# A change to a kernel

A Trainium2 kernel in raw Bass for eight cores. Each change is traced through the code before it is run; then its result is given, and at the end why.

## The inputs

From the reference program:

~~~python
kernel_name = 'mk_recurrent_d1_jaxref_2048_3093e5'
def setup_inputs(seed: int = 0):
    np.random.seed(seed)
    _w = jnp.asarray
    def _L0_attn_setup():
        import jax, jax.numpy as jnp
        import numpy as np
        D_MODEL = 2048
        N_STATE = 256
        RANK = 64
        LEVELS = int(np.log2(N_STATE))
        B, S = (4, 4096)
        def _apply_butterfly(state, A_factors):
            b, s, n = state.shape
            x = state.reshape((b, s) + (2,) * LEVELS)
            for lvl in range(LEVELS):
                ax = 2 + lvl
                x = jnp.moveaxis(jnp.tensordot(x, A_factors[lvl], axes=[[ax], [0]]), -1, ax)
            return x.reshape(b, s, n)
        key = jax.random.key(seed)
        ks = jax.random.split(key, 7)
        u = jax.random.normal(ks[0], (B, S, D_MODEL), dtype=jnp.float32)
        A_factors = jax.random.normal(ks[1], (LEVELS, 2, 2), dtype=jnp.float32)
        A_factors = A_factors / jnp.linalg.norm(A_factors, axis=-1, keepdims=True)
        W_b_rank = jax.random.normal(ks[2], (D_MODEL, RANK), dtype=jnp.float32) * (1.0 / np.sqrt(D_MODEL))
        W_b_state = jax.random.normal(ks[3], (RANK, N_STATE), dtype=jnp.float32) * (1.0 / np.sqrt(RANK))
        W_c_rank = jax.random.normal(ks[4], (N_STATE, RANK), dtype=jnp.float32) * (1.0 / np.sqrt(N_STATE))
        W_c_model = jax.random.normal(ks[5], (RANK, D_MODEL), dtype=jnp.float32) * (1.0 / np.sqrt(RANK))
        D_vec = jax.random.normal(ks[6], (D_MODEL,), dtype=jnp.float32) * 0.02
        return {'u': u, 'A_factors': A_factors, 'W_b_rank': W_b_rank, 'W_b_state': W_b_state, 'W_c_rank': W_c_rank, 'W_c_model': W_c_model, 'D_vec': D_vec}
    _L0_attn_in = _L0_attn_setup()
    def _L0_ffn_setup():
        import jax, jax.numpy as jnp
        import numpy as np
        QMAX = 127.0
        QMIN = -128.0
        key = jax.random.key(seed)
        k1, k2, k3 = jax.random.split(key, 3)
        B, N, D, O = (4, 4096, 2048, 2048)
        x = jax.random.normal(k1, (B, N, D), dtype=jnp.float32)
        weight = jax.random.normal(k2, (O, D), dtype=jnp.float32)
        bias = jax.random.normal(k3, (O,), dtype=jnp.float32)
        return {'x': x, 'weight': weight, 'bias': bias}
    _L0_ffn_in = _L0_ffn_setup()
    _d = {
        "L0_attn_u": _L0_attn_in["u"],
        "L0_attn_A_factors": _L0_attn_in["A_factors"],
        "L0_attn_W_b_rank": _L0_attn_in["W_b_rank"],
        "L0_attn_W_b_state": _L0_attn_in["W_b_state"],
        "L0_attn_W_c_rank": _L0_attn_in["W_c_rank"],
        "L0_attn_W_c_model": _L0_attn_in["W_c_model"],
        "L0_attn_D_vec": _L0_attn_in["D_vec"],
        "L0_ffn_weight": _L0_ffn_in["weight"],
        "L0_ffn_bias": _L0_ffn_in["bias"],
    }
    _x0 = _d["L0_attn_u"]
    _d["L0_attn_u"] = jax.random.normal(jax.random.fold_in(jax.random.key(seed), 1), (8, 4096, 2048), dtype=_x0.dtype)
    del _x0
    return _d
~~~

## The kernel

This version passes the check below.

~~~python
import numpy as np
import concourse.bass as bass
import concourse.mybir as mybir
from concourse.bass_utils import run_bass_kernel_spmd
from contextlib import ExitStack
F32 = mybir.dt.float32
F16 = mybir.dt.float16
ALU = mybir.AluOpType
AX = mybir.AxisListType
ACT = mybir.ActivationFunctionType
C = 32
NT = 16
D = 2048
EPS = 1e-5
M32 = float(1.5 * 2.0 ** 23)
M16 = 1536.0
NU = 6
NX = 3
SR = 8
NS = 4
NM, VS, QM, PW, RP, XS, A2 = 0, 1, 2, 3, 5, 7, 8
def ring(i, n):
    return 16 * (i // n + 1)
def build():
    nc = bass.Bass("TRN2", target_bir_lowering=False,
                   detect_race_conditions=False)
    u_h = nc.dram_tensor("u", [C * 128, D], F32, kind="ExternalInput").ap()
    A_h = nc.dram_tensor("A", [8, 2, 2], F32, kind="ExternalInput").ap()
    wbr_h = nc.dram_tensor("Wbr", [D, 64], F32, kind="ExternalInput").ap()
    wbs_h = nc.dram_tensor("Wbs", [64, 256], F32, kind="ExternalInput").ap()
    wcr_h = nc.dram_tensor("Wcr", [256, 64], F32, kind="ExternalInput").ap()
    wcm_h = nc.dram_tensor("Wcm", [64, D], F32, kind="ExternalInput").ap()
    dv_h = nc.dram_tensor("Dv", [D], F32, kind="ExternalInput").ap()
    wff_h = nc.dram_tensor("Wff", [D, D], F32, kind="ExternalInput").ap()
    bias_h = nc.dram_tensor("bias", [D], F32, kind="ExternalInput").ap()
    out_h = nc.dram_tensor("out", [C * 128, D], F32, kind="ExternalOutput").ap()
    with ExitStack() as es:
        sb = lambda n, s, dt=F32: es.enter_context(nc.sbuf_tensor(n, s, dt))
        pes = ExitStack()
        stg = [pes.enter_context(nc.sbuf_tensor(f"stg{i}", [128, D], F32)) for i in range(NS)]
        wq = pes.enter_context(nc.sbuf_tensor("wq", [128, 2, D], F16))
        pes.close()
        y16 = sb("y16", [128, 2, D], F16)
        zs = sb("zs", [128, 2, D], F16)
        xn = sb("xn", [128, 2, D], F16)
        uB5 = sb("ub5", [128, D])
        uB4 = sb("ub4", [128, D])
        ub = [sb(f"ub{i}", [128, D]) for i in range(4)] + [uB4, uB5]
        wT = sb("wT", [128, NT, D], F16)
        drep = sb("drep", [128, D], F16)
        brep = sb("brep", [128, D], F16)
        q32 = sb("q32", [128, D])
        v16 = sb("v16", [128, 2, D], F16)
        xT = sb("xT", [128, NX, NT, 128], F16)
        wbr2 = sb("wbr2", [128, NT, 64], F16)
        wcm16 = sb("wcm16", [128, D], F16)
        z2sb = sb("z2sb", [128, 2, 128], F16)
        stats = sb("stats", [128, SR, 16])
        wstat = sb("wstat", [128, NT, 4])
        exn = sb("exn", [128, 2])
        cst = sb("cst", [128, 1])
        ones32 = sb("ones32", [128, 128])
        ones16 = sb("ones16", [1, 128], F16)
        ident = sb("ident", [128, 128])
        ident16 = sb("ident16", [128, 128], F16)
        abuf = sb("abuf", [1, 32])
        arep = sb("arep", [64, 32])
        wbsA = sb("wbsA", [64, 256])
        wbsB = sb("wbsB", [64, 256])
        wbsT = sb("wbsT", [128, 2, 64])
        wcrS = sb("wcrS", [128, 2, 64])
        wsm = sb("wsm", [64, 64])
        wbrS = sb("wbrS", [128, NT, 64])
        wbrT = sb("wbrT", [64, 4, 128])
        ffnps = es.enter_context(nc.psum_tensor("ffnps", [128, D], F32))
        pps = ExitStack()
        tps = pps.enter_context(nc.psum_tensor("tps", [128, 2, NT, 128], F16))
        pps.close()
        zps = es.enter_context(nc.psum_tensor("zps", [128, D], F32))
        sem = lambda n: es.enter_context(nc.semaphore(n))
        ab_ld = sem("ab_ld")
        sm_ld = sem("sm_ld")
        wbr_ld = sem("wbr_ld")
        wcm_ld = sem("wcm_ld")
        row_ld = sem("row_ld")
        w_ld = [sem(f"w_ld{i}") for i in range(NS)]
        u_ld = [sem(f"u_ld{i}") for i in range(NU)]
        x_tr = [sem(f"x_tr{i}") for i in range(NX)]
        o_st = [sem(f"o_st{i}") for i in range(NU)]
        o_last = sem("o_last")
        d_cst = sem("d_cst")
        d_bf = sem("d_bf")
        d_ws = sem("d_ws")
        d_wd = sem("d_wd")
        d_we = sem("d_we")
        d_qm = sem("d_qm")
        d_sm = sem("d_sm")
        d_v = sem("d_v")
        d_rnd = sem("d_rnd")
        d_t = sem("d_t")
        d_s = sem("d_s")
        d_y = sem("d_y")
        d_sg = sem("d_sg")
        d_out = sem("d_out")
        a_pre = sem("a_pre")
        a_wq = sem("a_wq")
        a_we = sem("a_we")
        a_sum = sem("a_sum")
        a_sq = sem("a_sq")
        a_xn = sem("a_xn")
        a_z2 = sem("a_z2")
        a_zs = sem("a_zs")
        a_silu = sem("a_silu")
        p_pre = sem("p_pre")
        p_wt = sem("p_wt")
        p_z2 = sem("p_z2")
        p_z3 = sem("p_z3")
        p_ffn = sem("p_ffn")
        g_iota = sem("g_iota")
        g_pow = sem("g_pow")
        block = es.enter_context(nc.Block())
        st = lambda c, k, n=1: stats[:, c % SR, k:k + n]
        L = C - 1
        PARTS = [(0, 1024), (1024, 1536), (1536, 2048)]
        @block.sync
        def _(sync):
            def uload(c):
                if c >= NU:
                    sync.wait_ge(o_st[c % NU], ring(c - NU, NU))
                sync.dma_start(out=ub[c % NU][:],
                               in_=u_h[c * 128:(c + 1) * 128, :]).then_inc(u_ld[c % NU], 16)
            def transpose(c):
                sync.wait_ge(d_v, c + 1)
                if c >= NX:
                    sync.wait_ge(p_ffn, 2 * (c - NX) + 2)
                sync.dma_start_transpose(out=xT[:, c % NX, :, :],
                                         in_=v16[:, c % 2, :]).then_inc(x_tr[c % NX], 16)
            uload(0)
            uload(1)
            transpose(0)
            transpose(1)
            uload(2)
            uload(3)
            for c in range(C):
                if c + 4 < C:
                    if c == 0:
                        sync.wait_ge(p_wt, NT)
                    if c == 1:
                        sync.wait_ge(a_wq, NT)
                    uload(c + 4)
                if c + 2 < C:
                    transpose(c + 2)
            for k, (lo, hi) in enumerate(PARTS):
                sync.wait_ge(d_out, L + k + 1)
                sync.dma_start(out=out_h[L * 128:C * 128, lo:hi],
                               in_=ub[L % NU][:, lo:hi]).then_inc(o_last, 16)
            for i in range(NU - 1):
                sync.wait_ge(o_st[(L - NU + 1 + i) % NU], ring(L - NU + 1 + i, NU))
            sync.wait_ge(o_last, 48)
        @block.scalar
        def _(scalar):
            scalar.preload_act_table(ACT.Silu)
            scalar.dma_start(out=abuf[:], in_=A_h.rearrange("a b c -> (a b c)").rearrange(
                "(a b) -> a b", a=1)).then_inc(ab_ld, 16)
            scalar.dma_start(out=wbsA[:], in_=wbs_h).then_inc(sm_ld, 16)
            scalar.dma_start(out=wcrS[:], in_=wcr_h.rearrange("(j p) n -> p j n", p=128)
                             ).then_inc(sm_ld, 16)
            scalar.dma_start(out=wbrS[:], in_=wbr_h.rearrange("(t p) n -> p t n", p=128)
                             ).then_inc(wbr_ld, 16)
            def evict(done, dst, src):
                scalar.wait_ge(p_pre, done)
                scalar.activation(out=dst, in_=src, func=ACT.Identity).then_inc(a_pre, 1)
            def quant(oc):
                scalar.wait_ge(d_ws, 3 * oc + 3)
                if oc >= 2:
                    scalar.wait_ge(p_wt, oc - 1)
                scalar.activation(out=wq[:, oc % 2, :], in_=stg[oc % NS][:], func=ACT.Identity,
                                  scale=wstat[:, oc, 2:3], bias=cst[:, 0:1]).then_inc(a_wq, 1)
            def wevict(oc):
                scalar.wait_ge(p_wt, oc + 1)
                scalar.activation(out=wT[:, 8:16, oc * 128:(oc + 1) * 128],
                                  in_=tps[:, oc % 2, 8:16, :],
                                  func=ACT.Identity).then_inc(a_we, 1)
            def moments(c):
                scalar.wait_ge(u_ld[c % NU], ring(c, NU))
                if c >= 1:
                    scalar.wait_ge(d_qm, c)
                if c >= SR:
                    scalar.wait_ge(d_y, 2 * (c - SR) + 2)
                scalar.activation(out=q32[:], in_=ub[c % NU][:], func=ACT.Identity,
                                  scale=-1.0 / D, accum_out=st(c, NM)).then_inc(a_sum, 1)
                scalar.wait_ge(a_sum, c + 1)
                scalar.activation(out=q32[:], in_=ub[c % NU][:], func=ACT.Square,
                                  bias=st(c, NM), accum_out=st(c, VS)).then_inc(a_sq, 1)
            def xnorm(c):
                scalar.wait_ge(d_v, c + 1)
                if c >= 2:
                    scalar.wait_ge(d_s, c - 1)
                scalar.activation(out=xn[:, c % 2, :], in_=v16[:, c % 2, :], func=ACT.Identity,
                                  scale=st(c, XS)).then_inc(a_xn, 1)
            def z2evict(c):
                scalar.wait_ge(p_z2, 2 * c + 2)
                if c >= 2:
                    scalar.wait_ge(p_z3, 2 * (c - 2) + 2)
                scalar.activation(out=z2sb[:, c % 2, :], in_=zps[:, 0:128] if c else ffnps[:, 1024:1152],
                                  func=ACT.Identity).then_inc(a_z2, 1)
            def zevict(c):
                if c >= 2:
                    scalar.wait_ge(d_out, c - 1)
                for h in range(2):
                    scalar.wait_ge(p_z3, 2 * c + h + 1)
                    scalar.activation(out=zs[:, c % 2, h * 1024:(h + 1) * 1024],
                                      in_=zps[:, h * 1024:(h + 1) * 1024], func=ACT.Identity,
                                      scale=st(c, XS)).then_inc(a_zs, 1)
            def silu(c):
                scalar.wait_ge(d_y, 2 * c + 2)
                scalar.activation(out=y16[:, c % 2, :], in_=y16[:, c % 2, :],
                                  func=ACT.Silu).then_inc(a_silu, 1)
            evict(1, arep[:], ffnps[0:64, 0:32])
            evict(2, drep[:], zps[:])
            evict(3, brep[:], ffnps[:])
            evict(4, wbsT[:], ffnps[:, 0:128].rearrange("p (a b) -> p a b", a=2))
            evict(5, wsm[:], ffnps[0:64, 512:576])
            scalar.wait_ge(d_cst, 7)
            for oc in range(NT):
                if oc == 1:
                    moments(0)
                if oc == 5:
                    moments(1)
                quant(oc)
                if oc >= 1:
                    wevict(oc - 1)
                    if oc <= 8:
                        k = oc - 1
                        if k % 2 == 0:
                            evict(6 + k, wbrT[:], ffnps[0:64, 0:512].rearrange(
                                "p (a b) -> p a b", a=4))
                        else:
                            t = 4 * (k // 2)
                            evict(6 + k, wbr2[:, t:t + 4, :], ffnps[:, 512:768].rearrange(
                                "p (a b) -> p a b", a=4))
                if oc == 9:
                    z2evict(0)
            wevict(NT - 1)
            xnorm(0)
            for c in range(C):
                zevict(c)
                if c >= 1:
                    silu(c - 1)
                if c + 2 < C:
                    moments(c + 2)
                if c + 1 < C:
                    xnorm(c + 1)
                    z2evict(c + 1)
            for k, (lo, hi) in enumerate(PARTS):
                scalar.wait_ge(d_y, 2 * L + k + 1)
                scalar.activation(out=y16[:, L % 2, lo:hi], in_=y16[:, L % 2, lo:hi],
                                  func=ACT.Silu).then_inc(a_silu, 1)
        @block.vector
        def _(vector):
            vector.memset(exn[:], -0.5).then_inc(d_cst, 1)
            vector.memset(ones32[:], 1.0).then_inc(d_cst, 1)
            vector.memset(ones16[:], 1.0).then_inc(d_cst, 1)
            vector.memset(cst[:, 0:1], M16).then_inc(d_cst, 1)
            vector.wait_ge(g_iota, 1)
            vector.tensor_single_scalar(out=ident[:], in_=ident[:], scalar=0.0,
                                        op=ALU.is_equal).then_inc(d_cst, 1)
            vector.wait_ge(d_cst, 5)
            vector.tensor_copy(out=ident16[:], in_=ident[:]).then_inc(d_cst, 1)
            vector.engine_nop().then_inc(d_cst, 1)
            vector.wait_ge(a_pre, 1)
            vector.wait_ge(sm_ld, 32)
            cur, nxt = wbsA, wbsB
            for lvl in range(8):
                s = 2 ** (7 - lvl)
                vsrc = cur.ap().rearrange("p (nb two s) -> p nb two s", two=2, s=s)
                vdst = nxt.ap().rearrange("p (nb two s) -> p nb two s", two=2, s=s)
                for j in range(2):
                    vector.tensor_scalar(out=vdst[:, :, j, :], in0=vsrc[:, :, 1, :],
                                         scalar1=arep[:, 4 * lvl + 2 + j:4 * lvl + 3 + j],
                                         scalar2=None, op0=ALU.mult).then_inc(d_bf, 1)
                for j in range(2):
                    vector.wait_ge(d_bf, 4 * lvl + 1 + j)
                    vector.scalar_tensor_tensor(out=vdst[:, :, j, :], in0=vsrc[:, :, 0, :],
                                                scalar=arep[:, 4 * lvl + j:4 * lvl + j + 1],
                                                in1=vdst[:, :, j, :], op0=ALU.mult,
                                                op1=ALU.add).then_inc(d_bf, 1)
                vector.wait_ge(d_bf, 4 * lvl + 4)
                cur, nxt = nxt, cur
            def wscale(oc):
                vector.wait_ge(w_ld[oc % NS], ring(oc, NS))
                vector.reduce_max(out=wstat[:, oc, 0:1], in_=stg[oc % NS][:], axis=AX.X,
                                  apply_absolute_value=True).then_inc(d_ws, 1)
                vector.wait_ge(d_ws, 3 * oc + 1)
                vector.tensor_scalar(out=wstat[:, oc, 1:2], in0=wstat[:, oc, 0:1], scalar1=1e-8,
                                     scalar2=1.0 / 127.0, op0=ALU.max,
                                     op1=ALU.mult).then_inc(d_ws, 1)
                vector.wait_ge(d_ws, 3 * oc + 2)
                vector.reciprocal(out=wstat[:, oc, 2:3], in_=wstat[:, oc, 1:2]).then_inc(d_ws, 1)
            def wback(oc):
                vector.wait_ge(a_wq, oc + 1)
                vector.tensor_scalar(out=wq[:, oc % 2, :], in0=wq[:, oc % 2, :], scalar1=M16,
                                     scalar2=wstat[:, oc, 1:2], op0=ALU.subtract,
                                     op1=ALU.mult).then_inc(d_wd, 1)
            def wevict(oc):
                vector.wait_ge(p_wt, oc + 1)
                vector.tensor_copy(out=wT[:, 0:8, oc * 128:(oc + 1) * 128],
                                   in_=tps[:, oc % 2, 0:8, :]).then_inc(d_we, 1)
            def rowmax(c):
                vector.wait_ge(a_sq, c + 1)
                vector.reduce_max(out=st(c, QM), in_=q32[:], axis=AX.X).then_inc(d_qm, 1)
                vector.tensor_scalar(out=st(c, PW), in0=st(c, VS), scalar1=127.0 * 127.0 / D,
                                     scalar2=127.0 * 127.0 * EPS, op0=ALU.mult,
                                     op1=ALU.add).then_inc(d_sm, 1)
                vector.wait_ge(d_qm, c + 1)
                vector.wait_ge(d_sm, 4 * c + 1)
                vector.scalar_tensor_tensor(out=st(c, PW + 1), in0=st(c, PW), scalar=1e-24,
                                            in1=st(c, QM), op0=ALU.mult,
                                            op1=ALU.max).then_inc(d_sm, 1)
            def scaled(c):
                vector.wait_ge(g_pow, c + 1)
                vector.tensor_scalar(out=st(c, XS), in0=st(c, PW + 1), scalar1=st(c, RP + 1),
                                     scalar2=st(c, RP), op0=ALU.mult,
                                     op1=ALU.mult).then_inc(d_sm, 1)
                vector.tensor_scalar(out=st(c, A2), in0=st(c, RP + 1), scalar1=127.0,
                                     scalar2=None, op0=ALU.mult).then_inc(d_sm, 1)
                if c >= 2:
                    vector.wait_ge(x_tr[(c - 2) % NX], ring(c - 2, NX))
                    vector.wait_ge(a_xn, c - 1)
                vector.wait_ge(d_sm, 4 * c + 4)
                vector.tensor_scalar(out=v16[:, c % 2, :], in0=ub[c % NU][:], scalar1=st(c, NM),
                                     scalar2=st(c, A2), op0=ALU.add,
                                     op1=ALU.mult).then_inc(d_v, 1)
            def rnd(c):
                vector.wait_ge(p_z2, 2 * c + 2)
                sl = xT[:, c % NX, :, :].rearrange("p a b -> p (a b)")
                vector.tensor_scalar(out=sl, in0=sl, scalar1=M32, scalar2=M32, op0=ALU.add,
                                     op1=ALU.subtract).then_inc(d_rnd, 1)
            def yhalf(c, h):
                vector.wait_ge(p_ffn, 2 * c + h + 1)
                if c == 0:
                    vector.wait_ge(a_wq, NT)
                vector.scalar_tensor_tensor(out=y16[:, c % 2, h * 1024:(h + 1) * 1024],
                                            in0=ffnps[:, h * 1024:(h + 1) * 1024],
                                            scalar=st(c, XS),
                                            in1=brep[:, h * 1024:(h + 1) * 1024],
                                            op0=ALU.mult, op1=ALU.add).then_inc(d_y, 1)
            def ssum(c):
                vector.wait_ge(a_xn, c + 1)
                vector.tensor_mul(out=xn[:, c % 2, :], in0=xn[:, c % 2, :],
                                  in1=drep[:]).then_inc(d_t, 1)
                vector.wait_ge(d_t, c + 1)
                vector.wait_ge(a_zs, 2 * c + 2)
                vector.tensor_add(out=zs[:, c % 2, :], in0=zs[:, c % 2, :],
                                  in1=xn[:, c % 2, :]).then_inc(d_s, 1)
            def gate(c):
                vector.wait_ge(a_silu, c + 1)
                vector.wait_ge(d_s, c + 1)
                vector.tensor_mul(out=zs[:, c % 2, :], in0=zs[:, c % 2, :],
                                  in1=y16[:, c % 2, :]).then_inc(d_sg, 1)
                vector.wait_ge(d_sg, c + 1)
                vector.tensor_add(out=ub[c % NU][:], in0=zs[:, c % 2, :],
                                  in1=ub[c % NU][:]).then_inc(d_out, 1)
            for oc in range(NT):
                wscale(oc)
                if oc >= 1:
                    wback(oc - 1)
                if oc >= 2:
                    wevict(oc - 2)
                if oc == 1:
                    rowmax(0)
                if oc == 2:
                    scaled(0)
                if oc == 5:
                    rowmax(1)
                if oc == 6:
                    scaled(1)
                if oc == 9:
                    rnd(0)
            wback(NT - 1)
            wevict(NT - 2)
            wevict(NT - 1)
            for c in range(C):
                if c >= 1:
                    yhalf(c - 1, 1)
                ssum(c)
                if c >= 1:
                    gate(c - 1)
                yhalf(c, 0)
                if c + 2 < C:
                    rowmax(c + 2)
                if c + 1 < C:
                    rnd(c + 1)
                if c + 2 < C:
                    scaled(c + 2)
            for k, (lo, hi) in enumerate(PARTS):
                if k >= 1:
                    vector.wait_ge(p_ffn, 2 * L + k + 1)
                    vector.scalar_tensor_tensor(out=y16[:, L % 2, lo:hi], in0=ffnps[:, lo:hi],
                                                scalar=st(L, XS), in1=brep[:, lo:hi],
                                                op0=ALU.mult, op1=ALU.add).then_inc(d_y, 1)
                vector.wait_ge(a_silu, L + k + 1)
                vector.wait_ge(d_s, C)
                vector.tensor_mul(out=zs[:, L % 2, lo:hi], in0=zs[:, L % 2, lo:hi],
                                  in1=y16[:, L % 2, lo:hi]).then_inc(d_sg, 1)
                vector.wait_ge(d_sg, L + k + 1)
                vector.tensor_add(out=ub[L % NU][:, lo:hi], in0=zs[:, L % 2, lo:hi],
                                  in1=ub[L % NU][:, lo:hi]).then_inc(d_out, 1)
        @block.tensor
        def _(tensor):
            tensor.wait_ge(ab_ld, 16)
            tensor.wait_ge(d_cst, 7)
            tensor.matmul(ffnps[0:64, 0:32], ones32[0:1, 0:64], abuf[:],
                          start=True, stop=True).then_inc(p_pre, 1)
            tensor.wait_ge(row_ld, 32)
            for og in range(4):
                mm = tensor.matmul(zps[:, og * 512:(og + 1) * 512], ones16[:],
                                   drep[0:1, og * 512:(og + 1) * 512], start=True, stop=True)
                if og == 3:
                    mm.then_inc(p_pre, 1)
            tensor.wait_ge(a_pre, 1)
            for og in range(4):
                mm = tensor.matmul(ffnps[:, og * 512:(og + 1) * 512], ones16[:],
                                   brep[0:1, og * 512:(og + 1) * 512], start=True, stop=True)
                if og == 3:
                    mm.then_inc(p_pre, 1)
            tensor.wait_ge(d_bf, 32)
            tensor.wait_ge(a_pre, 3)
            tensor.transpose(ffnps[0:128, 0:64], wbsA[:, 0:128], ident[0:64, 0:64])
            tensor.transpose(ffnps[0:128, 64:128], wbsA[:, 128:256],
                             ident[0:64, 0:64]).then_inc(p_pre, 1)
            tensor.wait_ge(a_pre, 4)
            tensor.matmul(ffnps[0:64, 512:576], wbsT[:, 0, :], wcrS[:, 0, :],
                          start=True, stop=False)
            tensor.matmul(ffnps[0:64, 512:576], wbsT[:, 1, :], wcrS[:, 1, :],
                          start=False, stop=True).then_inc(p_pre, 1)
            def wtile(oc):
                tensor.wait_ge(d_wd, oc + 1)
                if oc >= 2:
                    tensor.wait_ge(d_we, oc - 1)
                    tensor.wait_ge(a_we, oc - 1)
                for t in range(NT):
                    mm = tensor.transpose(tps[:, oc % 2, t, :], wq[:, oc % 2, t * 128:(t + 1) * 128],
                                          ident16[:])
                    if t == NT - 1:
                        mm.then_inc(p_wt, 1)
            def z2(c):
                tensor.wait_ge(x_tr[c % NX], ring(c, NX))
                if c >= 1:
                    tensor.wait_ge(a_zs, 2 * (c - 1) + 2)
                for t in range(NT):
                    h = 64 * (t % 2)
                    mm = tensor.matmul(zps[h:h + 64, 0:128] if c else ffnps[h:h + 64, 1024:1152],
                                       wbr2[:, t, :], xT[:, c % NX, t, :],
                                       start=(t < 2), stop=(t >= NT - 2))
                    if t >= NT - 2:
                        mm.then_inc(p_z2, 1)
            def z3(c):
                tensor.wait_ge(a_z2, c + 1)
                if c >= 1:
                    tensor.wait_ge(a_zs, 2 * (c - 1) + 2)
                for og in range(4):
                    mm = tensor.matmul(zps[:, og * 512:(og + 1) * 512], z2sb[:, c % 2, :],
                                       wcm16[:, og * 512:(og + 1) * 512], start=True, stop=True)
                    if og % 2 == 1:
                        mm.then_inc(p_z3, 1)
            def ffn(c, h):
                tensor.wait_ge(d_rnd, c + 1)
                if c >= 1:
                    tensor.wait_ge(d_y, 2 * (c - 1) + h + 1)
                for t in range(NT):
                    for og in (2 * h, 2 * h + 1):
                        mm = tensor.matmul(ffnps[:, og * 512:(og + 1) * 512], xT[:, c % NX, t, :],
                                           wT[:, t, og * 512:(og + 1) * 512],
                                           start=(t == 0), stop=(t == NT - 1))
                        if t == NT - 1 and og == 2 * h + 1:
                            mm.then_inc(p_ffn, 1)
            for oc in range(8):
                wtile(oc)
                r = oc // 2
                if oc % 2 == 0:
                    if oc == 0:
                        tensor.wait_ge(wbr_ld, 16)
                        tensor.wait_ge(a_pre, 5)
                    for t in range(4):
                        mm = tensor.transpose(ffnps[0:64, t * 128:(t + 1) * 128],
                                              wbrS[:, 4 * r + t, :], ident[:])
                        if t == 3:
                            mm.then_inc(p_pre, 1)
                else:
                    tensor.wait_ge(a_pre, 6 + 2 * r)
                    for t in range(4):
                        mm = tensor.matmul(ffnps[:, 512 + t * 64:512 + (t + 1) * 64], wbrT[:, t, :],
                                           wsm[:], start=True, stop=True)
                        if t == 3:
                            mm.then_inc(p_pre, 1)
            tensor.wait_ge(a_pre, 13)
            z2(0)
            wtile(8)
            tensor.wait_ge(d_we, 8)
            tensor.wait_ge(a_we, 8)
            ffn(0, 0)
            for oc in range(9, NT):
                wtile(oc)
            tensor.wait_ge(wcm_ld, 32)
            tensor.wait_ge(d_we, NT)
            tensor.wait_ge(a_we, NT)
            z3(0)
            z2(1)
            ffn(0, 1)
            for c in range(1, C):
                z3(c)
                ffn(c, 0)
                if c + 1 < C:
                    z2(c + 1)
                    ffn(c, 1)
            tensor.wait_ge(d_y, 2 * (L - 1) + 2)
            for og in (2, 3):
                for t in range(NT):
                    mm = tensor.matmul(ffnps[:, og * 512:(og + 1) * 512], xT[:, L % NX, t, :],
                                       wT[:, t, og * 512:(og + 1) * 512],
                                       start=(t == 0), stop=(t == NT - 1))
                    if t == NT - 1:
                        mm.then_inc(p_ffn, 1)
        @block.gpsimd
        def _(gpsimd):
            gpsimd.iota(ident[:], pattern=[[1, 128]], base=0, channel_multiplier=-1,
                        allow_small_or_imprecise_dtypes=True).then_inc(g_iota, 1)
            def wload(oc):
                if oc >= NS:
                    gpsimd.wait_ge(a_wq, oc - NS + 1)
                gpsimd.dma_start(out=stg[oc % NS][:],
                                 in_=wff_h[oc * 128:(oc + 1) * 128, :]).then_inc(w_ld[oc % NS], 16)
            wload(0)
            wload(1)
            gpsimd.dma_start(out=drep[0:1, :], in_=dv_h.rearrange("(a b) -> a b", a=1)
                             ).then_inc(row_ld, 16)
            gpsimd.dma_start(out=brep[0:1, :], in_=bias_h.rearrange("(a b) -> a b", a=1)
                             ).then_inc(row_ld, 16)
            gpsimd.dma_start(out=wcm16[0:64, :], in_=wcm_h).then_inc(wcm_ld, 16)
            gpsimd.dma_start(out=wcm16[64:128, :], in_=wcm_h).then_inc(wcm_ld, 16)
            wload(2)
            wload(3)
            def power(c):
                gpsimd.wait_ge(d_sm, 4 * c + 2)
                gpsimd.tensor_tensor(out=st(c, RP, 2), in0=st(c, PW, 2), in1=exn[:],
                                     op=ALU.pow).then_inc(g_pow, 1)
            def store(c):
                gpsimd.wait_ge(d_out, c + 1)
                gpsimd.dma_start(out=out_h[c * 128:(c + 1) * 128, :],
                                 in_=ub[c % NU][:]).then_inc(o_st[c % NU], 16)
            gpsimd.wait_ge(d_cst, 7)
            for oc in range(NS, NT):
                wload(oc)
                if oc == 5:
                    power(0)
                if oc == 9:
                    power(1)
            for c in range(C):
                if c >= 1:
                    store(c - 1)
                if c + 2 < C:
                    power(c + 2)
    return nc
_CACHED = None
def _get_nc():
    global _CACHED
    if _CACHED is None:
        _CACHED = build()
    return _CACHED
def kernel(L0_attn_u, L0_attn_A_factors, L0_attn_W_b_rank, L0_attn_W_b_state,
           L0_attn_W_c_rank, L0_attn_W_c_model, L0_attn_D_vec, L0_ffn_weight,
           L0_ffn_bias):
    nc = _get_nc()
    f = lambda a: np.ascontiguousarray(np.asarray(a), dtype=np.float32)
    base = {
        "A": f(L0_attn_A_factors), "Wbr": f(L0_attn_W_b_rank),
        "Wbs": f(L0_attn_W_b_state), "Wcr": f(L0_attn_W_c_rank),
        "Wcm": f(L0_attn_W_c_model), "Dv": f(L0_attn_D_vec),
        "Wff": f(L0_ffn_weight), "bias": f(L0_ffn_bias),
    }
    u = f(L0_attn_u)
    in_maps = [dict(base, u=np.ascontiguousarray(u[i])) for i in range(8)]
    res = run_bass_kernel_spmd(nc, in_maps, core_ids=list(range(8)))
    return np.stack([np.asarray(res.results[i]["out"], dtype=np.float32)
                     for i in range(8)], axis=0)
~~~

## The check

Each version is built for the chip and then run in the instruction-level simulator with its race detector on. The run must end, and the outputs must be finite and agree with the reference within bounds. A version can fail by a data race, a semaphore race, a deadlock, NaN or inf, wrong values, a read of memory that it has not written, or a refusal by the build. The simulator fills memory that was never written with NaN and refuses most reads of bytes that still belong to an earlier tile.

## Change 1, to the kernel above

~~~diff
--- before.py
+++ after.py
@@ -58,6 +58,7 @@
         stats = sb("stats", [128, SR, 16])
         wstat = sb("wstat", [128, NT, 4])
         exn = sb("exn", [128, 2])
+        exm = sb("exm", [128, 1])
         cst = sb("cst", [128, 1])
         ones32 = sb("ones32", [128, 128])
         ones16 = sb("ones16", [1, 128], F16)
@@ -118,6 +119,7 @@
         p_ffn = sem("p_ffn")
         g_iota = sem("g_iota")
         g_pow = sem("g_pow")
+        g_ws = sem("g_ws")
         block = es.enter_context(nc.Block())
         st = lambda c, k, n=1: stats[:, c % SR, k:k + n]
         L = C - 1
@@ -171,7 +173,7 @@
                 scalar.wait_ge(p_pre, done)
                 scalar.activation(out=dst, in_=src, func=ACT.Identity).then_inc(a_pre, 1)
             def quant(oc):
-                scalar.wait_ge(d_ws, 3 * oc + 3)
+                scalar.wait_ge(g_ws, 2 * oc + 2)
                 if oc >= 2:
                     scalar.wait_ge(p_wt, oc - 1)
                 scalar.activation(out=wq[:, oc % 2, :], in_=stg[oc % NS][:], func=ACT.Identity,
@@ -221,7 +223,7 @@
             evict(3, brep[:], ffnps[:])
             evict(4, wbsT[:], ffnps[:, 0:128].rearrange("p (a b) -> p a b", a=2))
             evict(5, wsm[:], ffnps[0:64, 512:576])
-            scalar.wait_ge(d_cst, 7)
+            scalar.wait_ge(d_cst, 8)
             for oc in range(NT):
                 if oc == 1:
                     moments(0)
@@ -259,13 +261,14 @@
         @block.vector
         def _(vector):
             vector.memset(exn[:], -0.5).then_inc(d_cst, 1)
+            vector.memset(exm[:], -1.0).then_inc(d_cst, 1)
             vector.memset(ones32[:], 1.0).then_inc(d_cst, 1)
             vector.memset(ones16[:], 1.0).then_inc(d_cst, 1)
             vector.memset(cst[:, 0:1], M16).then_inc(d_cst, 1)
             vector.wait_ge(g_iota, 1)
             vector.tensor_single_scalar(out=ident[:], in_=ident[:], scalar=0.0,
                                         op=ALU.is_equal).then_inc(d_cst, 1)
-            vector.wait_ge(d_cst, 5)
+            vector.wait_ge(d_cst, 6)
             vector.tensor_copy(out=ident16[:], in_=ident[:]).then_inc(d_cst, 1)
             vector.engine_nop().then_inc(d_cst, 1)
             vector.wait_ge(a_pre, 1)
@@ -291,12 +294,6 @@
                 vector.wait_ge(w_ld[oc % NS], ring(oc, NS))
                 vector.reduce_max(out=wstat[:, oc, 0:1], in_=stg[oc % NS][:], axis=AX.X,
                                   apply_absolute_value=True).then_inc(d_ws, 1)
-                vector.wait_ge(d_ws, 3 * oc + 1)
-                vector.tensor_scalar(out=wstat[:, oc, 1:2], in0=wstat[:, oc, 0:1], scalar1=1e-8,
-                                     scalar2=1.0 / 127.0, op0=ALU.max,
-                                     op1=ALU.mult).then_inc(d_ws, 1)
-                vector.wait_ge(d_ws, 3 * oc + 2)
-                vector.reciprocal(out=wstat[:, oc, 2:3], in_=wstat[:, oc, 1:2]).then_inc(d_ws, 1)
             def wback(oc):
                 vector.wait_ge(a_wq, oc + 1)
                 vector.tensor_scalar(out=wq[:, oc % 2, :], in0=wq[:, oc % 2, :], scalar1=M16,
@@ -409,7 +406,7 @@
         @block.tensor
         def _(tensor):
             tensor.wait_ge(ab_ld, 16)
-            tensor.wait_ge(d_cst, 7)
+            tensor.wait_ge(d_cst, 8)
             tensor.matmul(ffnps[0:64, 0:32], ones32[0:1, 0:64], abuf[:],
                           start=True, stop=True).then_inc(p_pre, 1)
             tensor.wait_ge(row_ld, 32)
@@ -549,13 +546,26 @@
                 gpsimd.wait_ge(d_out, c + 1)
                 gpsimd.dma_start(out=out_h[c * 128:(c + 1) * 128, :],
                                  in_=ub[c % NU][:]).then_inc(o_st[c % NU], 16)
-            gpsimd.wait_ge(d_cst, 7)
+            def wscale(oc):
+                gpsimd.wait_ge(d_ws, oc + 1)
+                gpsimd.tensor_scalar(out=wstat[:, oc, 1:2], in0=wstat[:, oc, 0:1], scalar1=1e-8,
+                                     scalar2=1.0 / 127.0, op0=ALU.max,
+                                     op1=ALU.mult).then_inc(g_ws, 1)
+                gpsimd.wait_ge(g_ws, 2 * oc + 1)
+                gpsimd.tensor_tensor(out=wstat[:, oc, 2:3], in0=wstat[:, oc, 1:2], in1=exm[:],
+                                     op=ALU.pow).then_inc(g_ws, 1)
+            gpsimd.wait_ge(d_cst, 8)
+            wscale(0)
+            wscale(1)
             for oc in range(NS, NT):
                 wload(oc)
+                wscale(oc - 2)
                 if oc == 5:
                     power(0)
                 if oc == 9:
                     power(1)
+            wscale(NT - 2)
+            wscale(NT - 1)
             for c in range(C):
                 if c >= 1:
                     store(c - 1)
~~~

### Trace

**Step 1. Hunks in order.**
- `exm = sb("exm", [128, 1])`: new SBUF tensor, 4 bytes per partition.
- `g_ws = sem("g_ws")`: new semaphore.
- `quant`: the wait `d_ws >= 3*oc+3` becomes `g_ws >= 2*oc+2`.
- Scalar, tensor and gpsimd: the `d_cst` wait goes from 7 to 8.
- Vector prologue: one more memset (`exm` to -1.0), and the inner `d_cst` wait goes from 5 to 6.
- Vector `wscale`: the max/mult and the reciprocal are removed with their two `d_ws` waits. `d_ws` now rises by 1 per `oc`, not 3.
- Gpsimd: a new `wscale(oc)` waits `d_ws >= oc+1`, writes `wstat[:, oc, 1:2]` and `wstat[:, oc, 2:3]`, and raises `g_ws` by 2. It is called for 0 and 1 before the loop, as `wscale(oc - 2)` inside the loop between `wload(oc)` and `power`, and for 14 and 15 after the loop.

**Step 2. Do the `d_cst` counts still agree?** The vector increments are the memsets of `exn`, `exm`, `ones32`, `ones16` and `cst` (1 to 5), `is_equal` (6), the `ident16` copy (7) and `engine_nop` (8). The copy waits for 6, which includes `is_equal`. The three outside waits ask for 8, the full total, so `exm` and `cst` are written before any reader passes `wait_ge(d_cst, 8)`. The counts match.

**Step 3. Are the new operands legal for gpsimd?** `wstat` and `exm` are both SBUF F32, and no PSUM operand appears. The two new instructions read `[128, 1]` columns. The `pow` form with `tensor_tensor` on gpsimd already stands in `power`, with `exn[:]` as its second operand. On the arithmetic side, `pow(x, -1.0)` with x at least 1e-8/127 is finite and equals the reciprocal up to rounding. Space grows by a few bytes, so no sum is needed.

**Step 4. Who orders the readers of `wstat`?**
- Column 0 is written by the vector `reduce_max` and read by gpsimd after `wait_ge(d_ws, oc + 1)`. Only that instruction increments `d_ws`, so the count names the right row.
- Column 1 is written on gpsimd and read by its next instruction after `wait_ge(g_ws, 2 * oc + 1)`.
- Column 2 is read by `quant` after `g_ws >= 2*oc+2`.
- Vector `wback(oc)` reads column 1 after `a_wq >= oc+1`. That increment follows `quant(oc)`, which waited for both gpsimd writes of that row.

The data ordering is therefore complete through that chain. The removed waits on `d_ws` guarded only the removed instructions.

**Step 5. Can the queues all advance? First trips.**

The vector loop runs as follows.
- `oc=0`: `wscale(0)` takes `d_ws` to 1.
- `oc=1`: `wscale(1)` takes `d_ws` to 2, `wback(0)` needs `a_wq >= 1`, then `rowmax(0)` raises `d_sm` to 2.
- `oc=2`: `wscale(2)` takes `d_ws` to 3, `wback(1)` needs `a_wq >= 2`, `wevict(0)` needs `p_wt >= 1`, then `scaled(0)`.
- `oc=3`: `wscale(3)` would take `d_ws` to 4.

The first line of `scaled(0)` is `vector.wait_ge(g_pow, c + 1)`, which is `g_pow >= 1`.

Gpsimd runs as follows.
- `wscale(0)` needs `d_ws >= 1` and `wscale(1)` needs `d_ws >= 2`. Both are met, and `g_ws` reaches 4.
- `oc=4`: `wload(4)` needs `a_wq >= 1`. `quant(0)` waits for `g_ws >= 2`, so this is met. `wscale(2)` needs `d_ws >= 3`, which vector gives at the head of its `oc=2`. `g_ws` reaches 6.
- `oc=5`: `wload(5)` needs `a_wq >= 2`. `quant(1)` needs `g_ws >= 4` and comes after `moments(0)`, which needs only the `u_ld[0]` load, so this is met. Next comes `wscale(oc - 2)`, which is `wscale(3)`, and its first line waits for `d_ws >= 4`.
- Only after that does `if oc == 5: power(0)` run.

**Step 6. Question: can `d_ws` reach 4 before `power(0)` has run?** The only increments of `d_ws` are in vector `wscale`, one per `oc`. Before `scaled(0)`, vector has executed `wscale` for 0, 1 and 2, so `d_ws` is 3. The fourth increment lies in the `oc=3` trip, behind `scaled(0)` on the same in-order vector queue.

`scaled(0)` waits for `g_pow >= 1`, and `g_pow` is incremented only by `power`, whose first call is behind `wscale(3)` on gpsimd. The loop is closed: vector holds at `g_pow >= 1` with `d_ws = 3`, and gpsimd holds at `d_ws >= 4` with `g_pow = 0`. The Trainium skill's PSUM page calls the vector and gpsimd queues strict FIFO, so neither engine can step past its blocked wait.

**Step 7. Does any other engine break the cycle?** Scalar can run `quant(2)`, since `g_ws` is 6, and then stops at `quant(3)`, which asks for `g_ws >= 8`. Tensor follows with `wtile(0)` and `wtile(1)`, and `wtile(2)` then needs `d_wd >= 3`, which vector cannot give. Sync is at `transpose(0)`, waiting for `d_v >= 1`, which comes at the end of `scaled(0)`. None of them touches `g_pow` or `d_ws`. The stop does not depend on DMA timing.

In the earlier text `power(0)` stood behind `wload(5)` alone, which needs `a_wq >= 2`. Vector's three `d_ws` steps per row reached 6 inside its `oc=1` trip, ahead of `scaled(0)`, so that order could finish.

**Step 8. A later trip, briefly.** At gpsimd `oc=9`, `wscale(7)` wants `d_ws >= 8` ahead of `power(1)`. Vector's `scaled(1)` stands in its `oc=6` trip, where `d_ws` is 7. The same pattern would close again there, though the first one is met earlier. The tail calls `wscale(14)` and `wscale(15)` precede no `power` that vector's weight loop needs, so they add no cycle.

**Step 9. Weighing.** The ordering of `wstat`, the counts of `d_cst` and the legality of the new operands hold. The fault is the position of `wscale(oc - 2)` ahead of `power(0)`: gpsimd awaits vector's fourth row maximum while vector awaits gpsimd's first power. This is certain on every schedule and comes before any output is stored. The forecast is a deadlock.

Verdict before the run: it deadlocks (chance of passing: 2 in 100).

### Result

The version deadlocked.

~~~text
DeadlockException: Deadlock detected!
simulate(): machine quiescent with 5 timeline(s) still parked — deadlock:
  Core 0: DVE waits for PL, PL waits for DVE.
  Core 0: DVE is stuck at I-1008 (EventSemaphore, just before kernel.py:319): g_pow (Sem154) is 0 and must be >= 1. PL I-5362 (TensorTensor, kernel.py:543) would add 1, but comes 5 instructions after I-5357, where PL is stuck; 31 more instructions would add to it.
  Core 0: PL is stuck at I-5357 (EventSemaphore, just before kernel.py:551): d_ws (Sem127) is 3 and must be >= 4. DVE I-1014 (TensorReduce, kernel.py:295) would add 1, but comes 6 instructions after I-1008, where DVE is stuck; 12 more instructions would add to it.
  Core 0: SP is stuck at I-48 (EventSemaphore, just before kernel.py:138): d_v (Sem132) is 0 and must be >= 1. DVE I-1012 (TensorScalarPtr, kernel.py:328) would add 1, but comes 4 instructions after I-1008, where DVE is stuck; 31 more instructions would add to it.
  Core 0: ACT is stuck at I-248 (EventSemaphore, just before kernel.py:179): g_ws (Sem155) is 6 and must be >= 8. PL I-5358 (TensorScalarPtr, kernel.py:551) would add 1, but comes 1 instruction after I-5357, where PL is stuck; 25 more instructions would add to it.
  Core 0: PE is stuck at I-2091 (EventSemaphore, just before kernel.py:440): d_wd (Sem128) is 2 and must be >= 3. DVE I-1016 (TensorScalarPtr, kernel.py:299) would add 1, but comes 8 instructions after I-1008, where DVE is stuck; 13 more instructions would add to it.
~~~

## Trying a fix

Steps 5 and 6 found this: DVE at g_pow 0 of 1 is scaled(0), and PL at d_ws 3 of 4 is wscale(3), ahead of power(0). Step 8 names the same slip at power(1) behind wscale(7). Both powers must precede that trip's wscale(oc - 2).

~~~diff
--- before.py
+++ after.py
@@ -560,9 +560,9 @@
             for oc in range(NS, NT):
                 wload(oc)
-                wscale(oc - 2)
                 if oc == 5:
                     power(0)
                 if oc == 9:
                     power(1)
+                wscale(oc - 2)
             wscale(NT - 2)
             wscale(NT - 1)
~~~

power(0) now needs only wload(5) and d_sm >= 2, both reachable with d_ws at 3. power(1) needs d_sm >= 6, which rowmax(1) supplies before scaled(1). Each other trip needs a_wq >= oc - 3 and d_ws >= oc - 1, both reachable, and the row order of g_ws is kept. The reuse of stg stays ordered through d_ws, g_ws and a_wq. What remains open is the gpsimd arithmetic or a fault hidden later, which weighs little. Chance of passing: 92 in 100.

The patched version passed the check.

The run confirms that both cycles are gone and that the outputs meet the bounds; the patched version was not run on a chip. The patch cures the fault, adds no wait and keeps all of the moved work. It gives up only the earlier place of `wscale(3)` and `wscale(7)`. "Both powers must precede" is too strong: placing DVE's `scaled(0)` and `scaled(1)` one trip later would also break both cycles, though no run tested that.

## Why change 1 failed

The rule comes from the code and the message: two in-order streams stop for good when each waits on an increment that lies behind the other's wait and that nothing else supplies. Before the change the row arithmetic ran on DVE itself, so the waits ahead of `power(0)` and `power(1)` on Pool's queue needed no row that DVE reduces only after `scaled(0)` or `scaled(1)`: `wload(5)` asks for `a_wq >= 2` and `wload(9)` for `a_wq >= 6`. On a chip it would hang too (not run): the Trainium skill's hang guide names an unsatisfiable set of semaphore waits as a usual cause.

The trace in hindsight. The forecast was right, and by the real cause. Steps 5 and 6 decided it, and the stops that step 7 gives for the other engines agree with the message.

Step 8's second cycle recounts correctly: `wscale(7)` wants 8, and DVE would hold at 7 in `scaled(1)`. No run reached it, and the patched version lacks it, because `power(1)` now precedes `wscale(7)`.

Step 3's claim that `pow` with -1.0 matches the reciprocal up to rounding rested on no printed line; the patched version, which keeps that `pow`, settles it for the check's bounds only.

To carry over. When small per-row work moves from one in-order engine to another that also feeds the first, list both queues in order. For each new wait, check that its increment does not lie behind a wait served only by something later on the new engine's queue.
